# Mamba scan woven with attention, MLP, gated linear attention and expert MLP

A Trainium2 kernel in raw Bass, and a series of changes to it. Each change is traced through the code, then its result is given.

Each turn handles one batch element of 512 tokens, and `weave` merges a `scan_part` (state-space scan) and a `rest_part` (attention, MLP, gated linear attention, experts) into one instruction stream per engine by comparing yielded positions. PSUM banks 0-1 and 2-5 are handed out by rings `A` and `B`, whose `ready` and `freed` semaphores order filling against emptying; `D` is the last two banks. In attention the tensor engine writes transposed scores of an `ST` unit into ring `B`, ScalarE applies `Exp` into a slot of `probT`, and the tensor engine multiplies that slot with `vaug` into `D`, `LAG` iterations later, counting in `pv_done`. The causal row maximum has already been added, negated, through extra rows of `qT` and `kT`. `heads_out(i)` copies a finished `D[i % 2]` into `qT[:, i]` and signals `d_free`.

## The inputs

The reference program's inputs, by name, type and shape:

~~~text
L0_attn_x: float32 [8, 512, 256]
L0_attn_in_proj_w: float32 [256, 1024]
L0_attn_conv_w: float32 [512, 1, 4]
L0_attn_conv_b: float32 [512]
L0_attn_x_proj_w: float32 [512, 160]
L0_attn_dt_proj_w: float32 [128, 512]
L0_attn_dt_proj_b: float32 [512]
L0_attn_out_proj_w: float32 [512, 256]
L0_attn_A_log: float32 [512, 16]
L0_attn_D_param: float32 [512]
L0_ffn_ln1_w: float32 [256]
L0_ffn_ln2_w: float32 [256]
L0_ffn_Wq: float32 [256, 256]
L0_ffn_Wk: float32 [256, 256]
L0_ffn_Wv: float32 [256, 256]
L0_ffn_Wo: float32 [256, 256]
L0_ffn_A: float32 [256, 16]
L0_ffn_B: float32 [16, 1024]
L0_ffn_W_in_base: float32 [1024, 256]
L0_ffn_W_up_base: float32 [1024, 256]
L0_ffn_W_down: float32 [256, 1024]
L1_attn_Wq: float32 [256, 128]
L1_attn_Wk: float32 [256, 128]
L1_attn_Wv: float32 [256, 256]
L1_attn_Wgk1: float32 [256, 16]
L1_attn_Wgk2: float32 [16, 128]
L1_attn_bgk2: float32 [128]
L1_attn_Wg: float32 [256, 256]
L1_attn_g_norm_weight: float32 [64]
L1_attn_Wo: float32 [256, 256]
L1_ffn_router_w: float32 [32, 256]
L1_ffn_gate_w: float32 [32, 96, 256]
L1_ffn_up_w: float32 [32, 96, 256]
L1_ffn_down_w: float32 [32, 256, 96]
~~~

## The kernel

This version passes the check below. Parts that the changes do not touch are left out, as marked.

~~~python
from contextlib import ExitStack
import numpy as np
import concourse.bass as bass
from concourse import mybir
F32 = mybir.dt.float32
BF16 = mybir.dt.bfloat16
ALU = mybir.AluOpType
ACT = mybir.ActivationFunctionType
AX = mybir.AxisListType
P = 128
BATCH, SEQ, HID = 8, 512, 256
NT = SEQ // P
NF = HID // P
INTER, NSTATE, DTRANK, KCONV = 512, 16, 128, 4
NCT = INTER // P
NSSM = DTRANK + 2 * NSTATE
HEADS, HD, RANK, FFN = 16, 16, 16, 1024
HPT = 4
NQT = HEADS // HPT
GH, GK, GV, CHUNK = 4, 32, 64, 64
NCHUNK = SEQ // CHUNK
GHK, GHV = GH * GK, GH * GV
EXPERTS, EI, TOPK = 32, 96, 4
NFT = FFN // P
NMT = EXPERTS * EI // P
NWT = NFT + NMT
WT = 2 * NF * P + HID
MASKED = -3.0e38
ATT, MLP, MLP_END, GLA, MOE, TURN_END = 22, 78, 128, 130, 166, 298
AT = {"ln": 3, "in": 8, "conv": 14, "u": 26, "ssm": 30, "dtn": 38, "dt": 46, "units": 66, "out": 262, "end": 272}
NSU, NTU = NT * (NT + 1), NQT * NT
LAG = 1
def att_max(u):
    return ATT + 0.9 * (u + 1)
def att_out(u):
    return ATT + 22 + 1.8 * (u + 1)
def mlp(f):
    return MLP + 6 * (f + 1) if f < NFT else MOE + 5.4 * (f - NFT + 1)
def unit_at(unit):
    return AT["units"] + (AT["out"] - 6 - AT["units"]) * unit / (NSTATE // 2 * NCT)
def weave(rest, scan):
    start = next(scan)
    for position in rest:
        while start is not None and start <= position:
            start = next(scan, None)
    while start is not None:
        start = next(scan, None)
RESIDENT = [
    ("m_in", NF * 2 * INTER), ("m_x", NCT * NSSM), ("m_dt", INTER), ("m_out", NCT * HID),
    ("conv_w", NCT * KCONV), ("conv_b", NCT), ("dt_b", NCT), ("a_log", NCT * NSTATE), ("skip", NCT),
    ("ln1", NF), ("ln2", NF),
    ("wq", NF * NQT * P), ("wk", NF * NQT * P), ("wv", NF * HID), ("mod_a", NF * RANK),
    ("g_q", NF * GHK), ("g_k", NF * GHK), ("g_v", NF * GHV), ("g_g", NF * GHV), ("g_gk1", NF * RANK),
    ("g_bias", 1), ("g_o", NF * HID), ("router", NF * EXPERTS),
]
OFFSET = {}
# ... lines 57 to 60 left out
RES = _at
class Signal:
    def __init__(self, sem, per, primed=False):
        self.sem, self.per, self.primed = sem, per, primed
    def at(self, turn, k):
        return (turn + 1) * self.per + k if self.primed else turn * self.per + k
class Steps(Signal):
    def __init__(self, sem, name, counted):
        super().__init__(sem, counted.get(name, 1))
        self.n, self.name, self.counted = 0, name, counted
    def step(self, instruction):
        self.n += 1
        return self.n
    def named(self, turn, name):
        return self.at(turn, self.counted.get(name, 1))
class Ring:
    def __init__(self, sem, name, banks, jobs):
# ... lines 78 to 86 left out
        for _, e, width in jobs:
# ... lines 88 to 92 left out
            at += width
    def bank(self, key):
        return self.banks[self.slots[self.index[key]][0]]
    def filled_at(self, turn, key):
        return self.ready.at(turn, self.index[key] + 1)
    def freed_sem(self, key):
        return self.freed[self.jobs[self.index[key]][1]].sem
    def freed_at(self, turn, key):
        j = self.index[key]
        return self.freed[self.jobs[j][1]].at(turn, self.count[j])
    def before(self, key):
        j, found = self.index[key], {}
        for slot in self.slots[j]:
            mine = [i for i, slots in enumerate(self.slots) if slot in slots]
            here = [i for i in mine if i < j]
            last = (0, here[-1]) if here else (-1, mine[-1])
            e = self.jobs[last[1]][1]
            found[e] = max(found.get(e, last), last)
        return found
    def room(self, turn, key):
        return [(self.freed[e].sem, self.freed[e].at(turn, self.count[i] + ago * self.freed[e].per))
                for e, (ago, i) in self.before(key).items()]
def rest_jobs():
    jobs = [("zT", c, "act") for c in range(NF)]
    jobs += [("q", i, "act") for i in range(NQT)] + [("k", i, "dve") for i in range(NQT)]
    jobs += [("v", i, "dve") for i in range(2)]
    jobs += [("S", u, "dve", 2) for u in range(NSU)] + [("nmT", i, "dve") for i in range(NQT)]
    jobs += [("ST", u, "act", HPT) for u in range(NTU)] + [("OT", i, "dve") for i in range(NQT)]
    jobs += [("oT", c, "act") for c in range(NF)] + [("mod", 0, "act"), ("hA", 0, "dve")]
    for f in range(NFT):
        jobs += [("gate", f, "act"), ("up", f, "dve")]
    jobs += [("nT", c, "act") for c in range(NF)]
    jobs += [("low", 0, "act"), ("gk", 0, "act"), ("gq", 0, "act"), ("gkey", 0, "act")]
    jobs += [("gv", i, "dve") for i in range(2)] + [("gg", i, "act") for i in range(2)]
    jobs += [("kdT", 0, "act")]
    jobs += [("dS", c, "dve") for c in range(NCHUNK - 1)] + [("AT", t, "dve") for t in range(NT)]
    jobs += [("GO", t, "act") for t in range(NT)] + [("goT", c, "act") for c in range(NF)]
    jobs += [("gout", i, "dve") for i in range(2)]
    jobs += [("mT", c, "act") for c in range(NF)] + [("rt", 0, "dve"), ("wT", 0, "act")]
    for f in range(NFT, NWT):
        jobs += [("gate", f, "act"), ("up", f, "dve"), ("share", f, "dve")]
    return [((job[0], job[1]), job[2], job[3] if len(job) > 3 else 1) for job in jobs]
def scan_jobs():
    jobs = [("T", c, "act") for c in range(NF)] + [("hid", c, "act") for c in range(NCT)]
    jobs += [("gate", c, "act") for c in range(NCT)] + [("ssm", i, "act") for i in range(2)]
    jobs += [("dtT", 0, "act"), ("bcT", 0, "act")] + [("dtp", c, "act") for c in range(NCT)]
    jobs += [("out", i, "dve") for i in range(2)]
    return [((name, i), e, 1) for name, i, e in jobs]
def build(nc, counted, x, w, wt, mod_b, wo, g_gk2, g_norm, out):
    with ExitStack() as ctx:
        used = [0]
        def sb(name, floats, dt=F32, parts=P):
            used[0] += floats * (2 if dt == BF16 else 4)
            return ctx.enter_context(nc.sbuf_tensor(name, [parts, floats], dt))
        def sem(name):
            return ctx.enter_context(nc.semaphore(name))
        res = sb("resident", RES)
        def weight(name):
            at, n = OFFSET[name]
            return res[:, at:at + n]
# ... lines 153 to 167 left out
        g_g = weight("g_g").rearrange("p (c n) -> p c n", c=NF)
        g_gk1 = weight("g_gk1").rearrange("p (c n) -> p c n", c=NF)
        g_bias = weight("g_bias")
        g_o = weight("g_o").rearrange("p (c n) -> p c n", c=NF)
        router = weight("router").rearrange("p (c n) -> p c n", c=NF)
        modb = sb("modb", FFN, parts=RANK)
        gk2 = sb("gk2", GHK, parts=RANK)
        gnorm = sb("gnorm", GV)
        wo_a = sb("wo_a", NF * RANK)[:, :].rearrange("p (c r) -> p c r", c=NF)
        ident = sb("ident", P)
        ident_b = sb("ident_b", P, BF16)
        causal = sb("causal", P, BF16)
        causal_t = sb("causal_t", P, BF16)
        k_one = sb("k_one", 1)
        tri = sb("tri", GH * CHUNK)
        blockdiag = sb("blockdiag", GHV)
        chunk_starts = sb("chunk_starts", SEQ)
        expert_starts = sb("expert_starts", NT * EXPERTS)
        select = sb("select", NMT * P, BF16, parts=3 * EXPERTS)
        minus_half = sb("minus_half", 16)
        g_nbias = sb("g_nbias", 1)
        xa = sb("xa", NT * HID)[:, :].rearrange("p (t d) -> p t d", t=NT)
        xnT = sb("xnT", NF * SEQ)[:, :].rearrange("p (c t) -> p c t", c=NF)
        hid_dtu = sb("hid_dtu", NCT * (SEQ + KCONV - 1))
        hid = hid_dtu[:, :].rearrange("p (c t) -> p c t", c=NCT)
# ... lines 193 to 217 left out
        xT = sb("xT", NF * SEQ)[:, :].rearrange("p (c t) -> p c t", c=NF)
        hT_all = sb("hT", NF * SEQ)
        hT = hT_all[:, :].rearrange("p (c t) -> p c t", c=NF)
        NSLOT = 3
        wslot = sb("wslot", NSLOT * WT)[:, :].rearrange("p (s n) -> p s n", s=NSLOT)
        R = sb("rest", 20 * SEQ)
        def area(first, n, count=1):
            return R[:, first * SEQ:first * SEQ + n * count]
        qT = area(0, SEQ, NQT).rearrange("p (c t) -> p c t", c=NQT)
        kT = area(4, SEQ, NQT).rearrange("p (c t) -> p c t", c=NQT)
        HW = P // HPT
        vaug = area(8, HEADS * HW, NT).rearrange("p (t h d) -> p t h d", t=NT, h=HEADS)
        NPT = 2
        probT = area(12, HPT * SEQ, NPT).rearrange("p (s r q) -> p s r q", s=NPT, r=HPT)
        nmax = area(12, NQT * SEQ).rearrange("p (t i m) -> p t i m", t=NT, i=NQT)
        gmod = area(16, SEQ)[0:RANK, :]
        tanhT = area(17, SEQ)[0:RANK, :]
        o_tok = nrm
        oT = xT
        act_gate = area(0, SEQ, 2).rearrange("p (s t) -> p s t", s=2)
        inner = area(2, SEQ, 2).rearrange("p (s t) -> p s t", s=2)
        gq = area(4, SEQ)
        gkey = area(5, SEQ)
        kg = area(6, SEQ)
        cs = area(7, SEQ)
        e_q, e_kg, e_kd = area(8, SEQ), area(9, SEQ), area(10, SEQ)
        at_m = area(8, GH * CHUNK, NT).rearrange("p (t n) -> p t n", t=NT)
        qbd = area(11, SEQ, 4).rearrange("p (c h i) -> p c h i", c=NCHUNK, h=GH)
        gv = area(15, GHV, NT).rearrange("p (t n) -> p t n", t=NT)
        gg = area(17, GHV, NT).rearrange("p (t n) -> p t n", t=NT)
        kd_tok = area(19, SEQ).rearrange("p (t n) -> p t n", t=NT)
        g_abs, g_relu, g_log, lowT = (area(i, SEQ) for i in range(4))
        state = R[:, 0:NCHUNK * GHV].rearrange("p (c n) -> p c n", c=NCHUNK)
        go = nrm
# ... lines 252 to 257 left out
        NE = NT * EXPERTS
        rt = {n: area(4, SEQ, 4)[:, i * NE:(i + 1) * NE] for i, n in
              enumerate(("e", "gt", "eq", "pre", "sel", "lm"))}
        stats = sb("stats", NT * 6)[:, :].rearrange("p (t n) -> p t n", t=NT)
        mv = sb("mv", NT * 2)[:, :].rearrange("p (t n) -> p t n", t=NT)
        rs, rs2 = sb("rs", NT), sb("rs2", NT)
        maxima = sb("maxima", NT * HEADS * NT)[:, :].rearrange("p (t r i j) -> p t r i j", t=NT, r=HPT, i=NQT)
        prob_sum = sb("prob_sum", NT * HEADS)[:, :].rearrange("p (i t r) -> p i t r", i=NQT, t=NT)
        g_ss = sb("g_ss", NT * GH)
        small = sb("small", 16 * NT)
        psum = ctx.enter_context(nc.psum_tensor("bank", [P, 8 * 512], F32))
        bank = [psum[:, i * 512:(i + 1) * 512] for i in range(8)]
        def banks(key):
            slots = B.slots[B.index[key]]
            first, n = 2 + slots[0], len(slots)
            return psum[:, first * 512:(first + n) * 512].rearrange("p (r n) -> p r n", r=n)
        A = Ring(sem, "scan_bank", bank[0:2], scan_jobs())
        B = Ring(sem, "rest_bank", bank[2:6], rest_jobs())
        D = bank[6:8]
        d_free = Signal(sem("d_free"), NT + 2, primed=True)
        weights_in = sem("weights_in")
        consts = sem("consts")
        const_steps = sem("const_steps")
        prep = sem("prep")
        x_in = Signal(sem("x_in"), 16)
        xa_free = Signal(sem("xa_free"), 1, primed=True)
        bc_out = Signal(sem("bc_out"), 16)
        bc_in = [Signal(sem(f"bc_in{i}"), 16 * NSTATE // 4) for i in range(2)]
        pair_used = Signal(sem("pair_used"), NSTATE // 2, primed=True)
        NU = NSTATE // 2 * NCT
        decay_ready = Signal(sem("decay_ready"), NU)
        decay_used = Signal(sem("decay_used"), NU)
        unit_done = Signal(sem("unit_done"), NU)
        unit_added = Signal(sem("unit_added"), NU)
        w_in = [Signal(sem(f"w_in{i}"), 16 * len(range(i, NWT, NSLOT))) for i in range(NSLOT)]
        down_done = Signal(sem("down_done"), NWT, primed=True)
        inner_ready = Signal(sem("inner_ready"), NWT, primed=True)
        cleared = Signal(sem("cleared"), 1, primed=True)
        pv_done = Signal(sem("pv_done"), NTU)
        out_stored = Signal(sem("out_stored"), 16, primed=True)
        sv = Steps(sem("scan_dve_steps"), "scan_v", counted)
        sp_ = Steps(sem("scan_pool_steps"), "scan_p", counted)
        sa = Steps(sem("scan_act_steps"), "scan_a", counted)
        rv = Steps(sem("rest_dve_steps"), "rest_v", counted)
        rp = Steps(sem("rest_pool_steps"), "rest_p", counted)
        ra = Steps(sem("rest_act_steps"), "rest_a", counted)
        mark = {}
        bc_dram = nc.dram_tensor("bc_dram", [2 * NSTATE, SEQ], F32).ap()
        def marked(name, k):
            mark[name] = k
            return k
        passed = sem("passed")
        def apart(eng):
            eng.sem_inc(passed, 1)
        block = ctx.enter_context(nc.Block())
        @block.sync
        def _(sp):
# ... lines 315 to 318 left out
            sp.dma_start(gnorm[:, :], g_norm.partition_broadcast(P)).then_inc(weights_in, 16)
            sp.dma_start(area(0, SEQ).rearrange("p (c n) -> p c n", c=NF),
                         wo.rearrange("(c p) n -> p c n", p=P)).then_inc(weights_in, 16)
            def scan_in(turn):
# ... lines 323 to 329 left out
                for pair in range(NSTATE // 2):
                    yield unit_at(NCT * (pair - 1)) + 4 if pair > 1 else AT["dtn"] + 3
                    sp.wait_ge(pair_used.sem, pair_used.at(turn, pair - 1))
                    rows = bc_dram.rearrange("(g n) t -> g n t", g=2)[:, 2 * pair:2 * pair + 2, :]
                    sp.dma_start(bc[:, pair % 2], rows.partition_broadcast(P)).then_inc(bc_in[pair % 2].sem, 16)
            def rest_io(turn):
                for f in range(NWT):
                    yield mlp(f - NSLOT) if f >= NFT + NSLOT or NSLOT <= f < NFT else MLP_END if f >= NFT else 1
                    sp.wait_ge(down_done.sem, down_done.at(turn, f - NSLOT + 1 if f >= NSLOT else max(g for g in range(NWT) if g % NSLOT == f) + 1 - NWT))
                    sp.dma_start(wslot[:, f % NSLOT, :], wt[f]).then_inc(w_in[f % NSLOT].sem, 16)
                yield TURN_END - 5
                sp.wait_ge(rv.sem, rv.named(turn, "x_out"))
                sp.dma_start(out[bass.ds(turn, 1)].rearrange("b (t p) d -> p (b t) d", p=P), xb).then_inc(out_stored.sem, 16)
# ... lines 343 to 350 left out
        def _(pool):
            g = nc.gpsimd
            k = [0]
            def const(ins):
                k[0] += 1
                ins.then_inc(const_steps, 1)
                pool.wait_ge(const_steps, k[0])
            const(g.memset(ident[:, :], 0.0))
            const(g.affine_select(out=ident[:, :], in_=ident[:, :], compare_op=ALU.not_equal, fill=1.0,
                                  base=0, pattern=[[-1, P]], channel_multiplier=1))
            const(g.tensor_copy(ident_b[:, :], ident[:, :]))
            const(g.memset(causal[:, :], 0.0))
            const(g.affine_select(out=causal[:, :], in_=causal[:, :], compare_op=ALU.is_ge, fill=MASKED,
                                  base=0, pattern=[[-1, P]], channel_multiplier=1))
            const(g.memset(causal_t[:, :], 0.0))
            const(g.affine_select(out=causal_t[:, :], in_=causal_t[:, :], compare_op=ALU.is_ge, fill=MASKED,
                                  base=0, pattern=[[1, P]], channel_multiplier=-1))
            const(g.memset(k_one[:, :], 0.0))
            for r in range(HPT):
                const(g.affine_select(out=k_one[:, :], in_=k_one[:, :], compare_op=ALU.not_equal, fill=1.0,
                                      base=-(r * HW + HD), pattern=[[0, 1]], channel_multiplier=1))
            const(g.memset(area(8, 2 * SEQ, 4), 0.0))
            const(g.memset(vaug[:, :, :, HD:HD + 1], 1.0))
            const(g.memset(tri[:, :], 1.0))
            for half in range(2):
                part = tri[half * CHUNK:(half + 1) * CHUNK, :].rearrange("p (h i) -> p h i", h=GH)
                const(g.affine_select(out=part, in_=part, compare_op=ALU.is_ge, fill=0.0, base=0,
                                      pattern=[[0, GH], [1, CHUNK]], channel_multiplier=-1))
            const(g.memset(blockdiag[:, :], 0.0))
            for h in range(GH):
                const(g.memset(blockdiag[h * GK:(h + 1) * GK, h * GV:(h + 1) * GV], 1.0))
            const(g.memset(chunk_starts[:, :], 1.0))
            const(g.memset(chunk_starts[:, 0:SEQ:CHUNK], 0.0))
            const(g.memset(expert_starts[:, :], 1.0))
            const(g.memset(expert_starts[:, 0:NE:EXPERTS], 0.0))
            const(g.memset(select[:, :], 0.0))
            for part in range(3):
                rows = select[part * EXPERTS:(part + 1) * EXPERTS, :].rearrange("p (e i) -> p e i", e=EXPERTS)
                const(g.affine_select(out=rows, in_=rows, compare_op=ALU.not_equal, fill=1.0, base=0,
                                      pattern=[[-1, EXPERTS], [0, EI]], channel_multiplier=1))
            pool.sem_inc(cleared.sem, 1)
            g.memset(minus_half[:, :], -0.5).then_inc(consts, 1)
            pool.wait_ge(consts, 1)
            def power(steps, turn, out_, in_, scale, eps, n):
                s = steps.step(g.tensor_scalar(out_, in_, scale, eps, ALU.mult, ALU.add).then_inc(steps.sem, 1))
                pool.wait_ge(steps.sem, steps.at(turn, s))
                return steps.step(g.tensor_tensor(out_, out_, minus_half[:, 0:n], ALU.pow).then_inc(steps.sem, 1))
            def scan_part(turn):
# ... lines 399 to 422 left out
                pool.wait_ge(sp_.sem, sp_.at(turn, s + 1))
                apart(pool)
                marked("decay_zero", sp_.step(g.memset(decay_all[:, 0:4 * SEQ:SEQ], 0.0).then_inc(sp_.sem, 1)))
                for unit in range(NU):
# ... lines 427 to 435 left out
            def rest_part(turn):
                rp.n = 0
                pool.wait_ge(rv.sem, rv.named(turn, "mv0"))
                apart(pool)
                s = power(rp, turn, rs[:, :], mv[:, :, 1], 1.0, 1e-5, NT)
                marked("rs0", s)
                pool.wait_ge(rp.sem, rp.at(turn, s))
                s = rp.step(g.tensor_tensor(rs2[:, :], rs[:, :], rs[:, :], ALU.mult).then_inc(rp.sem, 1))
                pool.wait_ge(rp.sem, rp.at(turn, s))
                s = rp.step(g.tensor_tensor(rs2[:, :], rs2[:, :], mv[:, :, 1], ALU.mult).then_inc(rp.sem, 1))
                pool.wait_ge(rp.sem, rp.at(turn, s))
                apart(pool)
                marked("rs2", power(rp, turn, rs2[:, :], rs2[:, :], 1.0, 1e-6, NT))
                yield MLP_END - 2
                pool.wait_ge(rv.sem, rv.named(turn, "mv1"))
                apart(pool)
                marked("rs1", power(rp, turn, rs[:, :], mv[:, :, 1], 1.0, 1e-5, NT))
                pool.wait_ge(rv.sem, rv.named(turn, "att_done"))
                apart(pool)
                marked("qbd0", rp.step(g.memset(R[:, 11 * SEQ:15 * SEQ], 0.0).then_inc(rp.sem, 1)))
                yield GLA
                pool.wait_ge(ra.sem, ra.named(turn, "g_exp"))
                apart(pool)
                s = rp.step(g.tensor_scalar(cs, g_abs, 1.0, -1.0, ALU.add, ALU.add).then_inc(rp.sem, 1))
                pool.wait_ge(ra.sem, ra.named(turn, "g_log"))
                pool.wait_ge(rp.sem, rp.at(turn, s))
# ... lines 462 to 467 left out
                pool.wait_ge(rv.sem, rv.named(turn, "qg"))
                apart(pool)
                for h in range(GH):
                    rows = slice(h * GK, (h + 1) * GK)
                    s = rp.step(g.tensor_copy(qbd[rows, :, h, :], gq[rows, :].rearrange("p (c i) -> p c i", c=NCHUNK)).then_inc(rp.sem, 1))
                    pool.wait_ge(rp.sem, rp.at(turn, s))
                    apart(pool)
# ... lines 475 to 486 left out
                marked("rsm", power(rp, turn, rs[:, :], mv[:, :, 1], 1.0, 1e-5, NT))
                s = rp.step(g.memset(area(8, 2 * SEQ, 4), 0.0).then_inc(rp.sem, 1))
                pool.wait_ge(rp.sem, rp.at(turn, s))
                apart(pool)
                g.memset(vaug[:, :, :, HD:HD + 1], 1.0).then_inc(cleared.sem, 1)
                yield TURN_END
            for _ in scan_part(0):
# ... lines 494 to 499 left out
        def _(act):
# ... lines 501 to 508 left out
            act.wait_ge(prep, 3)
            def empty(ring, turn, key, dst, func=ACT.Copy, src=None, **kw):
                act.wait_ge(ring.ready.sem, ring.filled_at(turn, key))
                b = ring.bank(key)
                a.activation(dst, b[:, :] if src is None else src(b), func, **kw).then_inc(ring.freed_sem(key), 1)
            def scan_part(turn):
                sa.n = 0
# ... lines 516 to 561 left out
                    i.then_inc(decay_ready.sem, 1)
            def rest_part(turn):
                ra.n = 0
                for c in range(NF):
                    act.wait_ge(B.ready.sem, B.filled_at(turn, ("zT", c)))
                    b = B.bank(("zT", c))
                    a.activation(xT[:, c], b[:, :], ACT.Identity, scale=ln1[:, c:c + 1])
                    a.activation(hT[:, c], b[:, :], ACT.Identity, scale=ln2[:, c:c + 1]).then_inc(B.freed_sem(("zT", c)), 1)
                for i in range(NQT):
                    empty(B, turn, ("q", i), qT[:, i], scale=HD ** -0.5)
                yield ATT
                def heads_out(i):
                    act.wait_ge(pv_done.sem, pv_done.at(turn, NT * (i + 1)))
                    a.activation(qT[:, i], D[i % 2], ACT.Copy).then_inc(d_free.sem, 1)
                for u in range(NTU):
                    yield att_out(u)
                    j = u % NT
                    if u >= NPT:
                        act.wait_ge(pv_done.sem, pv_done.at(turn, u - NPT + 1))
                    act.wait_ge(B.ready.sem, B.filled_at(turn, ("ST", u)))
                    a.activation(probT[:, u % NPT, :, 0:SEQ - j * P], banks(("ST", u))[:, :, 0:SEQ - j * P], ACT.Exp)\
                        .then_inc(B.freed_sem(("ST", u)), 1)
                    if u % NT == 1 and u > NT:
                        heads_out(u // NT - 1)
                yield att_out(NTU) + 2
                heads_out(NQT - 1)
                for c in range(NF):
                    empty(B, turn, ("oT", c), oT[:, c])
                empty(B, turn, ("mod", 0), tanhT, ACT.Tanh, src=lambda b: b[0:RANK, :])
                yield MLP
                for f in range(NFT):
                    act.wait_ge(inner_ready.sem, inner_ready.at(turn, f - 1))
                    act.wait_ge(B.ready.sem, B.filled_at(turn, ("gate", f)))
                    b = B.bank(("gate", f))
                    i = a.activation(act_gate[:, f % 2], b[:, :], ACT.Silu)
                    i.then_inc(B.freed_sem(("gate", f)), 1)
# ... lines 598 to 656 left out
        def _(dve):
# ... lines 658 to 664 left out
            def bc2(ap, n):
                return ap.unsqueeze(2).broadcast_to([P, ap.shape[1], n])
            def norm_stats(steps, turn, src, st, mv_, name):
                for t in range(NT):
                    s = steps.step(d.bn_stats(st[:, t], src[:, t]).then_inc(steps.sem, 1))
                dve.wait_ge(steps.sem, steps.at(turn, s))
                apart(dve)
                for t in range(NT):
                    s = steps.step(d.bn_aggr(mv_[:, t], st[:, t]).then_inc(steps.sem, 1))
                return marked(name, s)
            def normalise(steps, turn, dst, src, mv_, r, s):
                dve.wait_ge(steps.sem, steps.at(turn, s))
                for t in range(NT):
                    s = steps.step(d.tensor_scalar(dst[:, t], src[:, t], mv_[:, t, 0:1], r[:, t:t + 1], ALU.subtract, ALU.mult).then_inc(steps.sem, 1))
                return s
# ... lines 680 to 750 left out
            def add_down(turn, use):
                for i in range(2):
                    t = slice(2 * i, 2 * i + 2)
                    s = rv.step(d.tensor_tensor(xb[:, t], xb[:, t], D[i][:, :].rearrange("p (t n) -> p t n", t=2), ALU.add).then_inc(rv.sem, 1))
                dve.wait_ge(rv.sem, rv.at(turn, s))
                dve.sem_inc(d_free.sem, 1)
                return s
            def rest_part(turn):
# ... lines 759 to 773 left out
                for i in range(NQT):
                    dve.wait_ge(B.ready.sem, B.filled_at(turn, ("k", i)))
                    b = B.bank(("k", i))
                    d.tensor_scalar(kT[:, i], b[:, :], k_one[:, :], None, ALU.add).then_inc(B.freed_sem(("k", i)), 1)
                dve.wait_ge(cleared.sem, cleared.at(turn, 0))
                for i in range(2):
                    dve.wait_ge(B.ready.sem, B.filled_at(turn, ("v", i)))
                    b = B.bank(("v", i))
                    d.tensor_copy(vaug[:, 2 * i:2 * i + 2, :, 0:HD], b[:, :].rearrange("p (t h d) -> p t h d", t=2, h=HEADS)).then_inc(B.freed_sem(("v", i)), 1)
                yield ATT
                u = 0
                for t in range(NT):
                    for j in range(t + 1):
                        for half in range(2):
# ... lines 788 to 791 left out
                            u += 1
                dve.wait_ge(B.freed_sem(("S", NSU - 1)), B.freed_at(turn, ("S", NSU - 1)))
                for t in range(NT):
                    s = rv.step(d.tensor_reduce(nmax[:, t, :, HD:P:HW].rearrange("p i r -> p r i"), maxima[:, t, :, :, 0:t + 1],
                                                AX.X, ALU.max, negate=True).then_inc(rv.sem, 1))
                marked("nmax", s)
                for i in range(NQT):
                    dve.wait_ge(B.ready.sem, B.filled_at(turn, ("nmT", i)))
                    d.tensor_tensor(qT[:, i], qT[:, i], B.bank(("nmT", i)), ALU.add).then_inc(B.freed_sem(("nmT", i)), 1)
                yield att_out(NTU) + 3
                for i in range(NQT):
                    dve.wait_ge(B.ready.sem, B.filled_at(turn, ("OT", i)))
                    b = B.bank(("OT", i)).rearrange("p (t r n) -> p t r n", t=NT, r=HPT)
                    s = rv.step(d.reciprocal(prob_sum[:, i], b[:, :, :, HD]).then_inc(rv.sem, 1))
                    dve.wait_ge(rv.sem, rv.at(turn, s))
                    s = rv.step(d.tensor_tensor(o_tok[:, :, i * HPT * HD:(i + 1) * HPT * HD].rearrange("p t (r d) -> p t r d", r=HPT), b[:, :, :, 0:HD],
                                                prob_sum[:, i].unsqueeze(3).broadcast_to([P, NT, HPT, HD]), ALU.mult).then_inc(rv.sem, 1))
                    dve.wait_ge(rv.sem, rv.at(turn, s))
                    dve.sem_inc(B.freed_sem(("OT", i)), 1)
# ... lines 811 to 965 left out
        def _(pe):
# ... lines 967 to 977 left out
            pe.wait_ge(prep, 5)
            def room(ring, turn, key):
                for freed, value in ring.room(turn, key):
                    pe.wait_ge(freed, value)
            def filled(ring, m):
                m.then_inc(ring.ready.sem, 1)
            def transposes(ring, turn, key, blocks):
                room(ring, turn, key)
                b = ring.bank(key)
                for cols, src in blocks:
                    m = t_.transpose(b[0:src.shape[1], cols], src, ident[0:src.shape[0], 0:src.shape[0]])
                filled(ring, m)
            def to_features(ring, turn, name, src):
                for c in range(NF):
                    transposes(ring, turn, (name, c), [(slice(t * P, (t + 1) * P), src[:, t, c * P:(c + 1) * P]) for t in range(NT)])
            def product(ring, turn, key, pairs, rows=P, cols=slice(0, 512)):
                room(ring, turn, key)
                b = ring.bank(key)
                for i, (lhsT, rhs) in enumerate(pairs):
                    m = t_.matmul(b[0:rows, cols], lhsT, rhs, start=(i == 0), stop=(i == len(pairs) - 1))
                filled(ring, m)
            def token_product(ring, turn, name, src, weights, width, parts):
                for i in range(2):
                    room(ring, turn, (name, i))
                    b = ring.bank((name, i))
                    for j in range(2):
                        t = 2 * i + j
                        for c in range(parts):
                            m = t_.matmul(b[:, j * 256:j * 256 + width], src[:, c, t * P:(t + 1) * P], weights[:, c],
                                          start=(c == 0), stop=(c == parts - 1))
                    filled(ring, m)
            def scan_part(turn):
# ... lines 1010 to 1032 left out
                yield AT["end"]
            def down(turn, f, use, first, last):
                if first:
                    pe.wait_ge(d_free.sem, d_free.at(turn, use))
                pe.wait_ge(inner_ready.sem, inner_ready.at(turn, f + 1))
                slot = wslot[:, f % NSLOT]
                for t in range(NT):
                    m = t_.matmul(D[t // 2][:, (t % 2) * HID:(t % 2 + 1) * HID], inner[:, f % 2, t * P:(t + 1) * P],
                                  slot[:, 2 * NF * P:], start=(first and t % 2 == 0), stop=last, skip_group_check=True)
                m.then_inc(down_done.sem, 1)
            def mlp_tile(turn, f, src, extra):
                pe.wait_ge(w_in[f % NSLOT].sem, w_in[f % NSLOT].at(turn, 16 * (f // NSLOT + 1)))
                slot = wslot[:, f % NSLOT]
                for n, name in enumerate(("gate", "up")):
                    pairs = [(slot[:, (n * NF + c) * P:(n * NF + c + 1) * P], src[:, c]) for c in range(NF)]
                    product(B, turn, (name, f), pairs + (extra if n == 0 else []))
            def rest_part(turn):
# ... lines 1050 to 1057 left out
                yield ATT
                pe.wait_ge(B.freed_sem(("q", NQT - 1)), B.freed_at(turn, ("q", NQT - 1)))
                pe.wait_ge(B.freed_sem(("v", 1)), B.freed_at(turn, ("v", 1)))
                u = 0
                for t in range(NT):
                    for j in range(t + 1):
                        for half in range(2):
                            room(B, turn, ("S", u))
                            b = banks(("S", u))
                            if j == t:
                                for k in range(2):
                                    t_.matmul(b[:, k], ident_b[:, :], causal[:, :].unsqueeze(1).broadcast_to([P, NQT, P]), start=True, stop=True)
                            for i in range(NQT):
                                for k in range(2):
                                    rows = slice((2 * half + k) * HW, (2 * half + k + 1) * HW)
                                    m = t_.matmul(b[:, k, i * P:(i + 1) * P], qT[rows, i, t * P:(t + 1) * P], kT[rows, i, j * P:(j + 1) * P],
                                                  start=(j < t and i == 0), stop=True, skip_group_check=True)
                            filled(B, m)
                            yield att_max(u)
                            u += 1
                pe.wait_ge(rv.sem, rv.named(turn, "nmax"))
                for i in range(NQT):
                    transposes(B, turn, ("nmT", i), [(slice(t * P, (t + 1) * P), nmax[:, t, i]) for t in range(NT)])
                pe.wait_ge(B.freed_sem(("nmT", NQT - 1)), B.freed_at(turn, ("nmT", NQT - 1)))
                for u in range(NTU + LAG):
                    if u < NTU:
                        i, j = u // NT, u % NT
                        room(B, turn, ("ST", u))
                        b = banks(("ST", u))
                        for k in range(HPT):
                            t_.matmul(b[:, k, 0:P], ident_b[:, :], causal_t[:, :], start=True, stop=True)
                        for k in range(HPT):
                            rows = slice(k * HW, (k + 1) * HW)
                            m = t_.matmul(b[:, k, 0:SEQ - j * P], kT[rows, i, j * P:(j + 1) * P], qT[rows, i, j * P:SEQ], start=False, stop=True, skip_group_check=True)
                        filled(B, m)
                    if u >= LAG:
                        w = u - LAG
                        i, j = w // NT, w % NT
                        if w % NT == 0:
                            pe.wait_ge(d_free.sem, d_free.at(turn, max(0, i - 1)))
                        pe.wait_ge(B.freed_sem(("ST", w)), B.freed_at(turn, ("ST", w)))
                        for r in range(HPT):
                            m = t_.matmul(D[i % 2][r * HW:(r + 1) * HW, j * P:SEQ], vaug[:, j, i * HPT + r], probT[:, w % NPT, r, 0:SEQ - j * P],
                                          start=(j == 0), stop=True, skip_group_check=True)
                        m.then_inc(pv_done.sem, 1)
                    yield att_out(u)
                for i in range(NQT):
                    pe.wait_ge(d_free.sem, d_free.at(turn, i + 1))
                    transposes(B, turn, ("OT", i), [(slice(t * P, (t + 1) * P), qT[:, i, t * P:(t + 1) * P]) for t in range(NT)])
                yield att_out(NTU) + 3
                pe.wait_ge(rv.sem, rv.named(turn, "att_done"))
                to_features(B, turn, "oT", o_tok)
                pe.wait_ge(B.freed_sem(("oT", 1)), B.freed_at(turn, ("oT", 1)))
                product(B, turn, ("mod", 0), [(wo_a[:, c], oT[:, c]) for c in range(NF)], rows=RANK)
                product(B, turn, ("hA", 0), [(mod_a[:, c], hT[:, c]) for c in range(NF)], rows=RANK)
                yield MLP
                pe.wait_ge(B.freed_sem(("hA", 0)), B.freed_at(turn, ("hA", 0)))
# ... lines 1115 to 1122 left out
                pe.wait_ge(B.freed_sem(("nT", 1)), B.freed_at(turn, ("nT", 1)))
                product(B, turn, ("low", 0), [(g_gk1[:, c], xT[:, c]) for c in range(NF)], rows=RANK)
                pe.wait_ge(B.freed_sem(("low", 0)), B.freed_at(turn, ("low", 0)))
                product(B, turn, ("gk", 0), [(gk2[:, :], lowT[0:RANK, :])])
# ... lines 1127 to 1198 left out
def kernel(**inputs):
    import concourse.bacc as _bacc
    from concourse.bass_utils import run_bass_kernel_spmd as _run
    get = {k: np.ascontiguousarray(v) for k, v in inputs.items()}
    def rows(a):
        return a.reshape(a.shape[0] // P, P, -1).transpose(1, 0, 2).reshape(P, -1)
    def spaced(a):
        o = np.zeros((HID, HEADS, P // HPT), a.dtype)
        o[:, :, 0:HD] = a.T.reshape(HID, HEADS, HD)
        return rows(o.reshape(HID, -1))
# ... lines 1209 to 1220 left out
    def tiles(gate, up, down):
        n = gate.shape[0] // P
        part = lambda a: a.reshape(n, P, NF, P).transpose(0, 3, 2, 1).reshape(n, P, NF * P)
        return np.concatenate([part(gate), part(up), down.reshape(n, P, HID)], axis=2)
# ... lines 1225 to 1233 left out
    for _ in range(2):
        nc = _bacc.Bacc("TRN2", target_bir_lowering=False, num_devices=1)
        args = {k: nc.dram_tensor(k, v.shape, mybir.dt.from_np(v.dtype), kind="ExternalInput").ap() for k, v in arrays.items()}
        args["out"] = nc.dram_tensor("out", (BATCH, SEQ, HID), F32, kind="ExternalOutput").ap()
# ... lines 1238 to 1241 left out
~~~

## The check

Each version is built for the chip and then run in the instruction-level simulator with its race detector on. The run must end, and the outputs must be finite and agree with the reference within bounds. A version can fail by a data race (a PSUM bank conflict among them), a semaphore race, a deadlock, NaN or inf, wrong values, a read of memory that it has not written, or a refusal by the build. The simulator fills memory that was never written with NaN and refuses most reads of bytes that still belong to an earlier tile.

## Change 1, to the kernel above

~~~diff
--- before.py
+++ after.py
@@ -28,8 +28,8 @@
 MASKED = -3.0e38
 ATT, MLP, MLP_END, GLA, MOE, TURN_END = 22, 78, 128, 130, 166, 298
 AT = {"ln": 3, "in": 8, "conv": 14, "u": 26, "ssm": 30, "dtn": 38, "dt": 46, "units": 66, "out": 262, "end": 272}
-NSU, NTU = NT * (NT + 1), NQT * NT
-LAG = 1
+NSU, NTU = NT * (NT + 1), 2 * NQT * NT
+LAG = 3
 def att_max(u):
     return ATT + 0.9 * (u + 1)
 def att_out(u):
@@ -117,7 +117,7 @@
     jobs += [("q", i, "act") for i in range(NQT)] + [("k", i, "dve") for i in range(NQT)]
     jobs += [("v", i, "dve") for i in range(2)]
     jobs += [("S", u, "dve", 2) for u in range(NSU)] + [("nmT", i, "dve") for i in range(NQT)]
-    jobs += [("ST", u, "act", HPT) for u in range(NTU)] + [("OT", i, "dve") for i in range(NQT)]
+    jobs += [("ST", u, "act", 2) for u in range(NTU)] + [("OT", i, "dve") for i in range(NQT)]
     jobs += [("oT", c, "act") for c in range(NF)] + [("mod", 0, "act"), ("hA", 0, "dve")]
     for f in range(NFT):
         jobs += [("gate", f, "act"), ("up", f, "dve")]
@@ -227,8 +227,8 @@
         kT = area(4, SEQ, NQT).rearrange("p (c t) -> p c t", c=NQT)
         HW = P // HPT
         vaug = area(8, HEADS * HW, NT).rearrange("p (t h d) -> p t h d", t=NT, h=HEADS)
-        NPT = 2
-        probT = area(12, HPT * SEQ, NPT).rearrange("p (s r q) -> p s r q", s=NPT, r=HPT)
+        NPT = 4
+        probT = area(12, 2 * SEQ, NPT).rearrange("p (s r q) -> p s r q", s=NPT, r=2)
         nmax = area(12, NQT * SEQ).rearrange("p (t i m) -> p t i m", t=NT, i=NQT)
         gmod = area(16, SEQ)[0:RANK, :]
         tanhT = area(17, SEQ)[0:RANK, :]
@@ -268,9 +268,8 @@
         psum = ctx.enter_context(nc.psum_tensor("bank", [P, 8 * 512], F32))
         bank = [psum[:, i * 512:(i + 1) * 512] for i in range(8)]
         def banks(key):
-            slots = B.slots[B.index[key]]
-            first, n = 2 + slots[0], len(slots)
-            return psum[:, first * 512:(first + n) * 512].rearrange("p (r n) -> p r n", r=n)
+            first = 2 + B.slots[B.index[key]][0]
+            return psum[:, first * 512:(first + 2) * 512].rearrange("p (r n) -> p r n", r=2)
         A = Ring(sem, "scan_bank", bank[0:2], scan_jobs())
         B = Ring(sem, "rest_bank", bank[2:6], rest_jobs())
         D = bank[6:8]
@@ -571,18 +570,18 @@
                     empty(B, turn, ("q", i), qT[:, i], scale=HD ** -0.5)
                 yield ATT
                 def heads_out(i):
-                    act.wait_ge(pv_done.sem, pv_done.at(turn, NT * (i + 1)))
+                    act.wait_ge(pv_done.sem, pv_done.at(turn, 2 * NT * (i + 1)))
                     a.activation(qT[:, i], D[i % 2], ACT.Copy).then_inc(d_free.sem, 1)
                 for u in range(NTU):
                     yield att_out(u)
-                    j = u % NT
+                    j = u // 2 % NT
                     if u >= NPT:
                         act.wait_ge(pv_done.sem, pv_done.at(turn, u - NPT + 1))
                     act.wait_ge(B.ready.sem, B.filled_at(turn, ("ST", u)))
                     a.activation(probT[:, u % NPT, :, 0:SEQ - j * P], banks(("ST", u))[:, :, 0:SEQ - j * P], ACT.Exp)\
                         .then_inc(B.freed_sem(("ST", u)), 1)
-                    if u % NT == 1 and u > NT:
-                        heads_out(u // NT - 1)
+                    if u % (2 * NT) == NPT - 1 and u > NPT:
+                        heads_out(u // (2 * NT) - 1)
                 yield att_out(NTU) + 2
                 heads_out(NQT - 1)
                 for c in range(NF):
@@ -1081,23 +1080,24 @@
                 pe.wait_ge(B.freed_sem(("nmT", NQT - 1)), B.freed_at(turn, ("nmT", NQT - 1)))
                 for u in range(NTU + LAG):
                     if u < NTU:
-                        i, j = u // NT, u % NT
+                        i, j, half = u // (2 * NT), u // 2 % NT, u % 2
                         room(B, turn, ("ST", u))
                         b = banks(("ST", u))
-                        for k in range(HPT):
+                        for k in range(2):
                             t_.matmul(b[:, k, 0:P], ident_b[:, :], causal_t[:, :], start=True, stop=True)
-                        for k in range(HPT):
-                            rows = slice(k * HW, (k + 1) * HW)
+                        for k in range(2):
+                            rows = slice((2 * half + k) * HW, (2 * half + k + 1) * HW)
                             m = t_.matmul(b[:, k, 0:SEQ - j * P], kT[rows, i, j * P:(j + 1) * P], qT[rows, i, j * P:SEQ], start=False, stop=True, skip_group_check=True)
                         filled(B, m)
                     if u >= LAG:
                         w = u - LAG
-                        i, j = w // NT, w % NT
-                        if w % NT == 0:
+                        i, j, half = w // (2 * NT), w // 2 % NT, w % 2
+                        if w % (2 * NT) == 0:
                             pe.wait_ge(d_free.sem, d_free.at(turn, max(0, i - 1)))
                         pe.wait_ge(B.freed_sem(("ST", w)), B.freed_at(turn, ("ST", w)))
-                        for r in range(HPT):
-                            m = t_.matmul(D[i % 2][r * HW:(r + 1) * HW, j * P:SEQ], vaug[:, j, i * HPT + r], probT[:, w % NPT, r, 0:SEQ - j * P],
+                        for k in range(2):
+                            r = 2 * half + k
+                            m = t_.matmul(D[i % 2][r * HW:(r + 1) * HW, j * P:SEQ], vaug[:, j, i * HPT + r], probT[:, w % NPT, k, 0:SEQ - j * P],
                                           start=(j == 0), stop=True, skip_group_check=True)
                         m.then_inc(pv_done.sem, 1)
                     yield att_out(u)
~~~

The change splits each attention output unit of four heads into two units of two heads, doubling `NTU`, raising `LAG` to 3 and giving `probT` four half-size slots. Two things are to be checked: whether the waits on `pv_done`, `d_free` and the `ST` frees order every reuse of `probT`, `D` and `qT` without a cycle, and whether the woven order stays satisfiable with `att_out` extending past `MLP`.

On ScalarE, `Exp` of unit u from 4 on waits for `pv_done` of u-3, so product u-4, the last reader of its `probT` slot, is done; with `LAG` 3 that product is issued in iteration u-1. Product w waits for the `ST` free that `Exp` w signals. An `ST` job holds two of four slots, so scores u need `Exp` u-2, which needs product u-6 from iteration u-3. `heads_out(i)` for i up to 2 follows `Exp` 8i+11 and needs product 8i+7, issued in iteration 8i+10, after every score unit reading `qT[:, i]`. From i = 2, `D[i % 2]` reopens in iteration 8i+3 and needs `heads_out(i-2)`, placed after `Exp` 8i-5. Every edge points to earlier work.

`weave` adds no scan piece when a rest position falls back. Attention ends at 105.4 on ScalarE, 106.4 on VectorE and 107 on the tensor engine, all between `unit_at` 6 (101.6) and 7 (107.6), and MLP positions from 78 follow. The sync queue's `down_done` wait at 84 precedes pair 2's load at 93.75, but pairs 0 and 1 load at 41 and unit 8, the first of pair 2, stands at 113.5.

Verdict: it passes the check.

Result: the version passed the check.

## Change 2, on top of change 1

~~~diff
--- before.py
+++ after.py
@@ -33,7 +33,7 @@
 def att_max(u):
     return ATT + 0.9 * (u + 1)
 def att_out(u):
-    return ATT + 22 + 1.8 * (u + 1)
+    return ATT + 22 + 0.9 * (u + 1)
 def mlp(f):
     return MLP + 6 * (f + 1) if f < NFT else MOE + 5.4 * (f - NFT + 1)
 def unit_at(unit):
@@ -268,8 +268,9 @@
         psum = ctx.enter_context(nc.psum_tensor("bank", [P, 8 * 512], F32))
         bank = [psum[:, i * 512:(i + 1) * 512] for i in range(8)]
         def banks(key):
-            first = 2 + B.slots[B.index[key]][0]
-            return psum[:, first * 512:(first + 2) * 512].rearrange("p (r n) -> p r n", r=2)
+            slots = B.slots[B.index[key]]
+            first, n = 2 + slots[0], len(slots)
+            return psum[:, first * 512:(first + n) * 512].rearrange("p (r n) -> p r n", r=n)
         A = Ring(sem, "scan_bank", bank[0:2], scan_jobs())
         B = Ring(sem, "rest_bank", bank[2:6], rest_jobs())
         D = bank[6:8]
~~~

The change halves the step of `att_out` and makes `banks` take its bank count from the job's slots instead of a fixed two. Two things are to be checked: whether every `S` and `ST` key holds exactly two adjacent slots in ascending order, and whether the new `att_out` positions weave scan and rest work so that no engine waits on work queued behind its own wait.

Ring `B` gets twelve one-slot jobs before the first `S`: two `zT`, four `q`, four `k`, two `v`. Each job advances the ring by `at += width`. Twenty `S` jobs of width 2 carry the count from 12 to 52, four `nmT` jobs to 56, then 32 `ST` jobs of width 2 follow. Every `S` and `ST` job starts at an even count, so over four banks its slots are 0 and 1, or 2 and 3, with no wrap. `len(slots)` is 2, and `first` with `r=n` names banks 2-3 or 4-5, the same columns for filler and reader.

`att_max(19)` is 40 and `att_out(0)` is 44.9. The last attention positions are 76.7 on the tensor engine and VectorE and 75.7 on ScalarE, below `MLP` at 78 and all between `unit_at` 1 (71.9) and 2 (77.9). `Exp` u stands at `att_out(u)`; scores u follow the yield of `att_out(u-1)` and product u-4 that of `att_out(u-2)`. Product w follows `att_out(w+2)` and needs `Exp` w at `att_out(w)`. Each of these waits looks to a lower position, so a scan piece placed ahead of a supplier is placed ahead of its wait too. The `OT` transposes, after `att_out(34)` = 75.5, wait for `heads_out(3)` at 75.7, with no scan unit between.

Verdict: it passes the check.

Result: the version passed the check.

## Change 3, on top of change 1

~~~diff
--- before.py
+++ after.py
@@ -33,7 +33,7 @@
 def att_max(u):
     return ATT + 0.9 * (u + 1)
 def att_out(u):
-    return ATT + 22 + 1.8 * (u + 1)
+    return ATT + 22 + 0.9 * (u + 1)
 def mlp(f):
     return MLP + 6 * (f + 1) if f < NFT else MOE + 5.4 * (f - NFT + 1)
 def unit_at(unit):
@@ -574,7 +574,7 @@
                     a.activation(qT[:, i], D[i % 2], ACT.Copy).then_inc(d_free.sem, 1)
                 for u in range(NTU):
                     yield att_out(u)
-                    j = u // 2 % NT
+                    j = u % NT
                     if u >= NPT:
                         act.wait_ge(pv_done.sem, pv_done.at(turn, u - NPT + 1))
                     act.wait_ge(B.ready.sem, B.filled_at(turn, ("ST", u)))
~~~

The change halves the step of `att_out` and computes the scalar engine's `j` for unit `u` as `u % NT` instead of `u // 2 % NT`. Two things are to be checked: whether the new `att_out` positions leave every engine's woven waits satisfiable, and whether the columns `Exp` moves from `banks(("ST", u))` into `probT` match those the tensor engine fills and later reads for that unit.

Attention positions run from `att_out(0)` = 44.9 to 76.7 on the tensor engine and VectorE and 75.7 on ScalarE, below `MLP` at 78 and all between `unit_at` 1 (71.9) and 2 (77.9). The attention positions rise on every engine, and `Exp` u at `att_out(u)` waits only for scores and products issued at lower positions. The waits hold.

The tensor engine uses `u // 2 % NT`, so units 0 to 3 have j = 0, 0, 1, 1; ScalarE now uses 0, 1, 2, 3. Unit 1 is read over 512 columns with 384 written, unit 2 over 384 with 256 written. `probT` starts at area 12 with two areas per slot. The pool's `g.memset(area(8, 2 * SEQ, 4), 0.0)` covers areas 8 to 15, which hold slots 0 and 1, so product 1 picks up stale `nmax` bytes: a wrong value, but written memory.

Slot 2 begins at area 16, past that memset. The printed views there, `gmod`, `tanhT`, `gv` and `gg`, serve later phases. In the first turn product 2 reads columns 256:384 of slot 2, which `Exp` 2 skipped: unwritten bytes of `rest`, met before any output is compared.

Verdict: it reads memory that it has not written, or goes out of bounds.

Result: the version read memory that it had not written, or went out of bounds.

~~~text
RuntimeError: Attempt to read data for sbuf tensor rest (id: 44) accessed memory that's partially uninitialized
~~~

## Change 4, to the kernel above

~~~diff
--- before.py
+++ after.py
@@ -571,7 +571,7 @@
                     empty(B, turn, ("q", i), qT[:, i], scale=HD ** -0.5)
                 yield ATT
                 def heads_out(i):
-                    act.wait_ge(pv_done.sem, pv_done.at(turn, NT * (i + 1)))
+                    act.wait_ge(pv_done.sem, pv_done.at(turn, 2 * NT * (i + 1)))
                     a.activation(qT[:, i], D[i % 2], ACT.Copy).then_inc(d_free.sem, 1)
                 for u in range(NTU):
                     yield att_out(u)
~~~

The change doubles the `pv_done` count that `heads_out(i)` waits for before copying `D[i % 2]` into `qT[:, i]`. Two things are to be checked: whether `pv_done` can reach `2 * NT * (i + 1)` without scalar engine work queued after that `heads_out(i)`, and whether the count for the last `i` lies within the `NTU` increments that `pv_done` receives in one turn.

On ScalarE `heads_out(0)` runs after `Exp` of u = 5, the first u with `u % NT == 1 and u > NT`; `Exp` 6 and all later units are queued behind it. Its wait now asks `pv_done` for 2 * 4 * 1 = 8, products 0 to 7. With `LAG = 1` the tensor engine issues product w in iteration w+1, after the scores of unit w+1. An `ST` job holds `HPT` = 4 slots, all of ring `B`, so scores u need the act free from `Exp` u-1.

After `Exp` 5, iteration 6 writes scores 6 and product 5, and `pv_done` stands at 6. Iteration 7 stops in `room` for `("ST", 7)`, needing the free of `Exp` 6. `Exp` 6 sits behind `heads_out(0)`; `heads_out(0)` needs products 6 and 7; product 6 comes after that `room`. The circle is closed, and scan work queued on ScalarE, `decay_ready` included, stops with it.

The count also outgrows the turn: i = 2 asks for 24 and i = 3 for 32, against `NTU` = 16 increments. Those waits stand later on the same queue, so the circle at `heads_out(0)` is met first.

Verdict: it deadlocks.

Result: the version deadlocked.

~~~text
DeadlockException: Deadlock detected!
simulate(): machine quiescent with 45 timeline(s) still parked — deadlock:
  core 0 I-128: parked on SemWait { wait: SyncWait { sync_type: semaphore, id: 124, ant_name: Some("down_done"), wait_mode: sem_ge_reg, wait_value: None, wait_reg: Some("SP_tmp_125") }, receive_overhead_ns: 0 }
  core 0 I-1536: parked on SemWait { wait: SyncWait { sync_type: semaphore, id: 127, ant_name: Some("pv_done"), wait_mode: sem_ge_reg, wait_value: None, wait_reg: Some("Activation_tmp_1533") }, receive_overhead_ns: 8 }
  core 0 I-1538: parked on DeviceAcquire { device: Engine { engine: Activation, component: WAIT_STAGE }, role: OTHER, parts: DeviceParts { mask: 65535, mode: 0 } }
[cut]
~~~

## Change 5, on top of change 1

This one passes the check and is taken as given; later changes start from it.

~~~diff
--- before.py
+++ after.py
@@ -33,7 +33,7 @@
 def att_max(u):
     return ATT + 0.9 * (u + 1)
 def att_out(u):
-    return ATT + 22 + 1.8 * (u + 1)
+    return ATT + 22 + 0.9 * (u + 1)
 def mlp(f):
     return MLP + 6 * (f + 1) if f < NFT else MOE + 5.4 * (f - NFT + 1)
 def unit_at(unit):
@@ -292,6 +292,7 @@
         down_done = Signal(sem("down_done"), NWT, primed=True)
         inner_ready = Signal(sem("inner_ready"), NWT, primed=True)
         cleared = Signal(sem("cleared"), 1, primed=True)
+        masked = Signal(sem("masked"), NTU)
         pv_done = Signal(sem("pv_done"), NTU)
         out_stored = Signal(sem("out_stored"), 16, primed=True)
         sv = Steps(sem("scan_dve_steps"), "scan_v", counted)
~~~

## Change 6, on top of change 5

~~~diff
--- before.py
+++ after.py
@@ -117,7 +117,7 @@
     jobs += [("q", i, "act") for i in range(NQT)] + [("k", i, "dve") for i in range(NQT)]
     jobs += [("v", i, "dve") for i in range(2)]
     jobs += [("S", u, "dve", 2) for u in range(NSU)] + [("nmT", i, "dve") for i in range(NQT)]
-    jobs += [("ST", u, "act", 2) for u in range(NTU)] + [("OT", i, "dve") for i in range(NQT)]
+    jobs += [("ST", u, "act", HPT) for u in range(NTU)] + [("OT", i, "dve") for i in range(NQT)]
     jobs += [("oT", c, "act") for c in range(NF)] + [("mod", 0, "act"), ("hA", 0, "dve")]
     for f in range(NFT):
         jobs += [("gate", f, "act"), ("up", f, "dve")]
@@ -292,7 +292,6 @@
         down_done = Signal(sem("down_done"), NWT, primed=True)
         inner_ready = Signal(sem("inner_ready"), NWT, primed=True)
         cleared = Signal(sem("cleared"), 1, primed=True)
-        masked = Signal(sem("masked"), NTU)
         pv_done = Signal(sem("pv_done"), NTU)
         out_stored = Signal(sem("out_stored"), 16, primed=True)
         sv = Steps(sem("scan_dve_steps"), "scan_v", counted)
~~~

The change makes each `ST` job reserve `HPT` slots of ring `B` instead of two and removes the `masked` signal. Two things are to be checked: whether `room` for `ST` unit `u` can be met without waiting on tensor engine work issued later under `LAG`, and whether `banks(("ST", u))` still gives both engines the same two banks, inside the slots that unit reserves.

With `HPT` = 4 slots an `ST` job takes all of ring `B`, so scores u wait for the act free of `Exp` u-1; unit 0 waits for the four `nmT` frees. `Exp` u-1 needs scores u-1, issued in iteration u-1, and `pv_done` of u-4, whose last product, u-5, `LAG` 3 places in iteration u-2. The copies between Exps ask no more: `heads_out(i)` after `Exp` 8i+11 needs product 8i+7 from iteration 8i+10, and only scores 8i+13 onward wait on Exps behind it. `room` in iteration u therefore depends on no attention work that the tensor engine issues later. The wider job shrinks overlap but closes no circle.

The ring count before the first `ST` is 12 + 40 + 4 = 56, and each job adds 4, so every `ST` starts at slot 0. `first` is 2, and `banks` returns banks 2 and 3 to the filling matmuls and to `Exp` alike; slots 2 and 3 are reserved and idle. Unit u+1 rewrites the same pair only after `room` sees `Exp` u. The count ends at 184, a multiple of four like the earlier 120, so later jobs keep their slots.

Verdict: it passes the check.

Result: the version passed the check.
